# A change to a kernel

A Trainium2 kernel in Tile for eight cores. Each change is traced through the code before it is run; then its result is given, and at the end why.

## The reference

~~~python
import numpy as np
import jax
import jax.numpy as jnp
def _softmax(x, axis=-1):
    return jax.nn.softmax(x, axis=axis)
def _gelu(x):
    return jax.nn.gelu(x, approximate=True)
def _silu(x):
    return jax.nn.silu(x)
def _sigmoid(x):
    return jax.nn.sigmoid(x)
def _layernorm(x, axis=-1, eps=1e-05):
    m = jnp.mean(x, axis=axis, keepdims=True)
    v = jnp.var(x, axis=axis, keepdims=True)
    return (x - m) / jnp.sqrt(v + eps)
def _scatter_add(tgt, idx, src, axis=0):
    return tgt.at[idx].add(src)
def _segment_sum(src, seg, n):
    return jax.ops.segment_sum(src, seg, n)
kernel_name = 'mk_sandwich_d1_jaxref_r4_343e3b'
def setup_float32(seed: int=0):
    np.random.seed(seed)
    _w = jnp.asarray
    def _L0_attn_setup():
        import jax, jax.numpy as jnp
        import numpy as np
        H = 16
        G = 4
        THETA = 10000.0
        def _rope(x, cos, sin):
            x0 = x[..., ::2]
            x1 = x[..., 1::2]
            r0 = x0 * cos - x1 * sin
            r1 = x0 * sin + x1 * cos
            return jnp.stack([r0, r1], axis=-1).reshape(x.shape)
        key = jax.random.key(0)
        ks = jax.random.split(key, 5)
        B, S, D = (2, 512, 256)
        return {'x': jax.random.normal(ks[0], (B, S, D), jnp.float32), 'Wq': jax.random.normal(ks[1], (D, D), jnp.float32) * 0.02, 'Wk': jax.random.normal(ks[2], (D, D // G), jnp.float32) * 0.02, 'Wv': jax.random.normal(ks[3], (D, D // G), jnp.float32) * 0.02, 'Wo': jax.random.normal(ks[4], (D, D), jnp.float32) * 0.02}
    _L0_attn_in = _L0_attn_setup()
    def _L0_ffn_setup():
        import jax, jax.numpy as jnp
        import numpy as np
        THRESH_FACTOR = 0.7
        def ternary_quantize(w):
            delta = THRESH_FACTOR * jnp.mean(jnp.abs(w))
            return jnp.where(w > delta, 1.0, jnp.where(w < -delta, -1.0, 0.0)).astype(w.dtype)
        key = jax.random.key(0)
        k1, k2, k3 = jax.random.split(key, 3)
        B, S, D_IN, D_OUT = (8, 1024, 256, 256)
        inp = {'input': jax.random.normal(k1, (B, S, D_IN), dtype=jnp.float32), 'weight': jax.random.normal(k2, (D_OUT, D_IN), dtype=jnp.float32) * (1.0 / np.sqrt(D_IN)), 'alpha': jnp.ones((1,), dtype=jnp.float32), 'bias': jax.random.normal(k3, (D_OUT,), dtype=jnp.float32) * (1.0 / np.sqrt(D_IN))}
        return inp
    _L0_ffn_in = _L0_ffn_setup()
    _d = {'L0_attn_x': _L0_attn_in['x'], 'L0_attn_Wq': _L0_attn_in['Wq'], 'L0_attn_Wk': _L0_attn_in['Wk'], 'L0_attn_Wv': _L0_attn_in['Wv'], 'L0_attn_Wo': _L0_attn_in['Wo'], 'L0_ffn_weight': _L0_ffn_in['weight'], 'L0_ffn_alpha': _L0_ffn_in['alpha'], 'L0_ffn_bias': _L0_ffn_in['bias']}
    _x0 = _d['L0_attn_x']
    _d['L0_attn_x'] = jax.random.normal(jax.random.fold_in(jax.random.key(0), 1), (8, 1024, 256), dtype=_x0.dtype)
    del _x0
    return _d
def reference_float32(L0_attn_x, L0_attn_Wq, L0_attn_Wk, L0_attn_Wv, L0_attn_Wo, L0_ffn_weight, L0_ffn_alpha, L0_ffn_bias):
    def _L0_attn_ref(x, Wq, Wk, Wv, Wo):
        import jax, jax.numpy as jnp
        import numpy as np
        H = 16
        G = 4
        THETA = 10000.0
        def _rope(x, cos, sin):
            x0 = x[..., ::2]
            x1 = x[..., 1::2]
            r0 = x0 * cos - x1 * sin
            r1 = x0 * sin + x1 * cos
            return jnp.stack([r0, r1], axis=-1).reshape(x.shape)
        B, S, D = x.shape
        hd = D // H
        Hkv = H // G
        q = x @ Wq
        k = x @ Wk
        v = x @ Wv
        k = jnp.repeat(k.reshape(B, S, Hkv, hd), G, axis=2)
        v = jnp.repeat(v.reshape(B, S, Hkv, hd), G, axis=2)
        inv = 1.0 / THETA ** (jnp.arange(0, D, 2, dtype=jnp.float32) / D)
        ang = jnp.arange(S, dtype=jnp.float32)[:, None] * inv[None, :]
        q = _rope(q, jnp.cos(ang)[None], jnp.sin(ang)[None])
        angk = ang[:, :hd // 2]
        k = _rope(k, jnp.cos(angk)[None, :, None, :], jnp.sin(angk)[None, :, None, :])
        q = q.reshape(B, S, H, hd).transpose(0, 2, 1, 3)
        k = k.transpose(0, 2, 1, 3)
        v = v.transpose(0, 2, 1, 3)
        scores = jnp.einsum('bhqd,bhkd->bhqk', q, k) / jnp.sqrt(jnp.float32(D))
        p = jax.nn.softmax(scores, axis=-1)
        o = jnp.einsum('bhqk,bhkd->bhqd', p, v)
        o = o.transpose(0, 2, 1, 3).reshape(B, S, D)
        return o @ Wo
    def _L0_ffn_ref(input, weight, alpha, bias):
        import jax, jax.numpy as jnp
        import numpy as np
        THRESH_FACTOR = 0.7
        def ternary_quantize(w):
            delta = THRESH_FACTOR * jnp.mean(jnp.abs(w))
            return jnp.where(w > delta, 1.0, jnp.where(w < -delta, -1.0, 0.0)).astype(w.dtype)
        w_ternary = ternary_quantize(weight)
        w_eff = w_ternary * alpha
        out = jnp.einsum('bsd,od->bso', input, w_eff) + bias
        return out
    x = L0_attn_x
    x = x + _layernorm(_L0_attn_ref(_layernorm(x, axis=-1), L0_attn_Wq, L0_attn_Wk, L0_attn_Wv, L0_attn_Wo), axis=-1)
    x = x + _layernorm(_L0_ffn_ref(_layernorm(x, axis=-1), L0_ffn_weight, L0_ffn_alpha, L0_ffn_bias), axis=-1)
    return x
_drawn_inputs = setup_float32
def setup_float32(seed=0):
    import zlib
    import numpy as np
    out = dict(_drawn_inputs(seed))
    spreads = {}
    factors = {'L0_attn_Wq': 3.738, 'L0_attn_Wk': 3.697, 'L0_ffn_bias': 8.0}
    for name, (base, spread) in spreads.items():
        noise = np.random.default_rng([zlib.crc32(name.encode()), seed]).standard_normal(out[name].shape)
        drawn = base * np.exp(spread * noise) if base else spread * noise
        out[name] = jnp.asarray(drawn.astype(out[name].dtype))
    for name, factor in factors.items():
        out[name] = (out[name] * factor).astype(out[name].dtype)
    return out
def setup_inputs():
    return {k: jnp.asarray(v).astype(jnp.bfloat16) for k, v in setup_float32(0).items()}
def reference(**inputs):
    out = reference_float32(**{k: v.astype(jnp.float32) for k, v in inputs.items()})
    return jax.tree.map(lambda v: v.astype(jnp.bfloat16), out)
~~~

## The kernel

This version passes the check below.

~~~python
import numpy as np
import ml_dtypes
from concourse import mybir
B, S, D = 8, 1024, 256
H, G, HKV, HD = 16, 4, 4, 16
NT = 8
CHUNKS = [(0, 2), (2, 4), (4, 6), (6, 7), (7, 8)]
LAG = 1
AF = mybir.ActivationFunctionType
ALU = mybir.AluOpType
AX = mybir.AxisListType
def input_shard_spec():
    return {"L0_attn_x": (("core_a", "core_b", "hbm"), None, None)}
def _tables():
    inv = (1.0 / np.power(np.float32(10000.0), np.arange(0, D, 2, dtype=np.float32) / np.float32(D))).astype(np.float32)
    tok = np.arange(S).reshape(128, NT).T.reshape(-1)
    ang = (tok.astype(np.float32)[:, None] * inv[None, :]).astype(np.float32).astype(np.float64)
    cos, sin = np.cos(ang), np.sin(ang)
    sign = np.where(np.arange(HD) % 2 == 0, -1.0, 1.0)
    q = np.zeros((128, HKV, S))
    for g in range(HKV):
        for hh in range(G):
            f = (g * G + hh) * (HD // 2) + np.arange(HD) // 2
            q[hh * 32:hh * 32 + 16, g] = cos[:, f].T
            q[hh * 32 + 16:hh * 32 + 32, g] = (sin[:, f] * sign[None, :]).T
    k = np.zeros((128, S))
    f = np.arange(HD) // 2
    for g in range(HKV):
        k[g * 16:g * 16 + 16] = cos[:, f].T
        k[64 + g * 16:64 + g * 16 + 16] = (sin[:, f] * sign[None, :]).T
    rep = np.zeros((128, HKV, 128))
    for g in range(HKV):
        for c in range(128):
            rep[g * 16 + c % 16, g, c] = 1.0
            rep[64 + g * 16 + c % 16, g, c] = 1.0
    bf = ml_dtypes.bfloat16
    return q.astype(bf), k.astype(bf), rep.astype(bf), np.eye(128).astype(bf)
def kernel(tc, ins, outs):
    nc = tc.nc
    bf, f32 = mybir.dt.bfloat16, mybir.dt.float32
    qtab_np, ktab_np, rep_np, id_np = _tables()
    qtab_d = nc.inline_tensor(qtab_np, name="qtab")
    ktab_d = nc.inline_tensor(ktab_np, name="ktab")
    rep_d = nc.inline_tensor(rep_np, name="rep")
    id_d = nc.inline_tensor(id_np, name="ident")
    x_d = ins["L0_attn_x"]
    out_d = outs[0]
    groups = [list(range(8))]
    ET = mybir.EngineType
    PE, DVE, ACT, POOL = ET.PE, ET.DVE, ET.Activation, ET.Pool
    import contextlib
    with contextlib.ExitStack() as es:
        cst = es.enter_context(tc.sbuf_pool(name="cst", bufs=1))
        wk = es.enter_context(tc.sbuf_pool(name="wk", bufs=4))
        pp = es.enter_context(tc.sbuf_pool(name="pp", bufs=7))
        sp = es.enter_context(tc.psum_pool(name="sp", bufs=2))
        avp = es.enter_context(tc.psum_pool(name="avp", bufs=1))
        mp = es.enter_context(tc.psum_pool(name="mp", bufs=1))
        x_sb = cst.tile([128, NT, D], bf, name="x_sb")
        xv = x_d[0].rearrange("(p t) d -> p t d", p=128)
        ident = cst.tile([128, 128], bf, name="ident")
        wk_raw = cst.tile([128, 2, 64], bf, name="wk_raw")
        wq_raw = cst.tile([128, 2, D], bf, name="wq_raw")
        ktab = cst.tile([128, S], bf, name="ktab_sb")
        rep = cst.tile([128, HKV, 128], bf, name="rep_sb")
        qtab = cst.tile([128, HKV, S], bf, name="qtab_sb")
        wv = cst.tile([128, 2, 64], bf, name="wv")
        wo = cst.tile([128, 2, D], bf, name="wo")
        fw = cst.tile([128, 2, D], bf, name="fw")
        bias = cst.tile([128, D], bf, name="bias")
        alpha = cst.tile([128, 1], bf, name="alpha")
        warm = cst.tile([128, 1], f32, name="warm")
        eps = cst.tile([128, 1], f32, name="eps")
        nc.vector.memset(eps[:], 1e-5)
        def wview(k):
            return ins[k][:, :].rearrange("(j p) n -> p j n", p=128)
        c0 = CHUNKS[0][1] * 128
        nc.scalar.dma_start(out=wk_raw[:], in_=wview("L0_attn_Wk"))
        nc.scalar.dma_start(out=wq_raw[:], in_=wview("L0_attn_Wq"))
        nc.scalar.activation(warm[:], eps[:], AF.Sqrt)
        nc.gpsimd.dma_start(out=ident[:], in_=id_d[:])
        nc.sync.dma_start(out=x_sb[:, 0:2], in_=xv[:, 0:2])
        nc.sync.dma_start(out=x_sb[:, 2:4], in_=xv[:, 2:4])
        nc.sync.dma_start(out=ktab[:], in_=ktab_d[:])
        nc.sync.dma_start(out=rep[:], in_=rep_d[:])
        nc.sync.dma_start(out=qtab[:, 0, 0:c0], in_=qtab_d[:, 0, 0:c0])
        nc.sync.dma_start(out=x_sb[:, 4:6], in_=xv[:, 4:6])
        nc.sync.dma_start(out=x_sb[:, 6:8], in_=xv[:, 6:8])
        nc.sync.dma_start(out=wv[:], in_=wview("L0_attn_Wv"))
        nc.sync.dma_start(out=qtab[:, 1:, 0:c0], in_=qtab_d[:, 1:, 0:c0])
        nc.sync.dma_start(out=qtab[:, :, c0:], in_=qtab_d[:, :, c0:])
        nc.sync.dma_start(out=wo[:], in_=wview("L0_attn_Wo"))
        nc.sync.dma_start(out=fw[:], in_=wview("L0_ffn_weight"))
        nc.sync.dma_start(out=bias[:], in_=ins["L0_ffn_bias"][None, :].to_broadcast([128, D]))
        nc.sync.dma_start(out=alpha[:], in_=ins["L0_ffn_alpha"][None, :].to_broadcast([128, 1]))
        nhalf = cst.tile([128, 8], f32, name="nhalf")
        nc.vector.memset(nhalf[:], -0.5)
        vext = cst.tile([128, NT, HKV, 17], bf, name="vext")
        nc.vector.memset(vext[:, :, :, 16:17], 1.0)
        onesm = cst.tile([128, 128], f32, name="onesm")
        nc.vector.memset(onesm[:], 0.7 / (D * D))
        wkk = cst.tile([128, 2, 2, 64], bf, name="wkk")
        wqq = [cst.tile([128, 2, G, 2, HD], bf, name=f"wqq{g}") for g in range(HKV)]
        def stack_k():
            nc.gpsimd.tensor_copy(wkk[:, :, 0], wk_raw[:])
            for e in range(2):
                nc.gpsimd.tensor_copy(wkk[:, :, 1].rearrange("p j (c e) -> p j c e", e=2)[:, :, :, e],
                                      wk_raw[:].rearrange("p j (c e) -> p j c e", e=2)[:, :, :, 1 - e])
        def stack_q(g):
            for j in range(2):
                wq_v = wq_raw[:, j, g * 64:(g + 1) * 64].rearrange("p (h c) -> p h c", c=HD)
                nc.gpsimd.tensor_copy(wqq[g][:, j, :, 0], wq_v)
                for e in range(2):
                    nc.gpsimd.tensor_copy(wqq[g][:, j, :, 1].rearrange("p h (c e) -> p h c e", e=2)[:, :, :, e],
                                          wq_v.rearrange("p h (c e) -> p h c e", e=2)[:, :, :, 1 - e])
        xnT = cst.tile([128, 2, S], bf, name="xnT")
        krep = cst.tile([128, HKV, S], bf, name="krep")
        qrot = cst.tile([128, HKV, S], bf, name="qrot")
        def bank(big, dt, shape):
            n = int(np.prod(shape))
            per = 512 if dt == f32 else 1024
            if big == 2:
                t = avp.tile([128, per], dt, name="av")
            elif big:
                t = sp.tile([128, 3 * per], dt, name="s_ps")
            else:
                t = mp.tile([128, per], dt, name="m_ps")
            v = t[:, 0:n]
            if len(shape) == 2:
                v = v.rearrange("p (a b) -> p a b", a=shape[0])
            if len(shape) == 3:
                v = v.rearrange("p (a b c) -> p a b c", a=shape[0], b=shape[1])
            return v
        sd0 = []
        def rstd_act(mv, n, nm):
            sd = wk.tile([128, n], f32, name=f"sd{nm}")
            nc.scalar.activation(sd[:], mv[:, :, 1], AF.Sqrt, bias=eps[:, 0:1])
            sd0.append(sd)
            r = wk.tile([128, n], f32, name=f"r{nm}")
            nc.vector.reciprocal(r[:], sd[:])
            return r
        def rstd_pool(mv, n, nm):
            ve = wk.tile([128, n], f32, name=f"ve{nm}")
            nc.gpsimd.tensor_scalar(ve[:], mv[:, :, 1], 1e-5, 1.0, ALU.add, ALU.mult)
            r = wk.tile([128, n], f32, name=f"rp{nm}")
            nc.gpsimd.tensor_tensor(r[:], ve[:], nhalf[:, 0:n], ALU.pow)
            return r
        def stats(srcs, nm):
            n = len(srcs)
            st = wk.tile([128, n, 6], f32, name=f"st_{nm}")
            mv = wk.tile([128, n, 2], f32, name=f"mv_{nm}")
            for i, s in enumerate(srcs):
                nc.vector.bn_stats(st[:, i], s)
            for i, s in enumerate(srcs):
                nc.vector.bn_aggr(mv[:, i], st[:, i])
            return mv
        def q_proj(g, t0, t1, big=False):
            n = (t1 - t0) * 128
            cs = slice(t0 * 128, t1 * 128)
            q_ps = bank(big, f32, [n])
            for j in range(2):
                nc.tensor.matmul(q_ps, lhsT=wqq[g][:, j].rearrange("p h a c -> p (h a c)"),
                                 rhs=xnT[:, j, cs], start=j == 0, stop=j == 1)
            nc.vector.tensor_tensor(qrot[:, g, cs], q_ps, qtab[:, g, cs], ALU.mult)
        kp = cst.tile([128, S], bf, name="kp")
        def k_rep(g, t0, t1, act, big):
            cs = slice(t0 * 128, t1 * 128)
            kr_ps = bank(big, f32, [(t1 - t0) * 128])
            nc.tensor.matmul(kr_ps, lhsT=rep[:, g], rhs=kp[:, cs], start=True, stop=True)
            if act:
                nc.scalar.copy(krep[:, g, cs], kr_ps)
            else:
                nc.vector.tensor_copy(krep[:, g, cs], kr_ps)
        def v_proj(t0, n):
            v_ps = bank(0, f32, [n, 64])
            for i in range(n):
                t = t0 + i
                for j in range(2):
                    nc.tensor.matmul(v_ps[:, i], lhsT=xnT[:, j, t * 128:(t + 1) * 128], rhs=wv[:, j], start=j == 0, stop=j == 1)
            nc.vector.tensor_copy(vext[:, t0:t0 + n, :, 0:16], v_ps.rearrange("p t (g c) -> p t g c", g=HKV))
        xc = cst.tile([128, NT, D], f32, name="xc")
        mvs = {}
        fr = {}
        FB = {0: 1, 2: 2, 4: 0, 6: 2}
        def f_st(t0):
            st = wk.tile([128, 2, 6], f32, name=f"st_x{t0}")
            for i in range(2):
                nc.vector.bn_stats(st[:, i], x_sb[:, t0 + i])
            fr[t0] = st
        def f_ag(t0):
            mv = cst.tile([128, 2, 2], f32, name=f"mv_x{t0}")
            for i in range(2):
                nc.vector.bn_aggr(mv[:, i], fr[t0][:, i])
                mvs[t0 + i] = mv[:, i, 0:1]
            fr[t0] = rstd_act(mv, 2, f"x{t0}") if t0 == 0 else rstd_pool(mv, 2, f"x{t0}")
        def f_xn(t0):
            fr[t0] = [fr[t0]]
            for i in range(2):
                t = t0 + i
                xn = wk.tile([128, D], bf, name="xn")
                nc.vector.tensor_scalar(xn[:], x_sb[:, t], mvs[t], fr[t0][0][:, i:i + 1], ALU.subtract, ALU.mult)
                fr[t0].append(xn)
        def f_tr(t0):
            xT_ps = bank(FB[t0], bf, [2, 256])
            for i in range(2):
                for j in range(2):
                    nc.tensor.transpose(xT_ps[:, j, i * 128:(i + 1) * 128], fr[t0][1 + i][:, j * 128:(j + 1) * 128], ident[:])
            fr[t0] = xT_ps
        def f_copy(t0):
            nc.vector.tensor_copy(xnT[:, :, t0 * 128:(t0 + 2) * 128], fr[t0])
        def f_kmm(t0):
            cs = slice(t0 * 128, (t0 + 2) * 128)
            k_ps = bank(2 if t0 == 0 else FB[t0], f32, [256])
            for j in range(2):
                nc.tensor.matmul(k_ps, lhsT=wkk[:, j].rearrange("p a c -> p (a c)"), rhs=xnT[:, j, cs], start=j == 0, stop=j == 1)
            fr[t0] = k_ps
        def f_kmul(t0):
            cs = slice(t0 * 128, (t0 + 2) * 128)
            nc.vector.tensor_tensor(kp[:, cs], fr[t0], ktab[:, cs], ALU.mult)
        def k_rep2(t0, where):
            cs = slice(t0 * 128, (t0 + 2) * 128)
            kr_ps = bank(where, f32, [2, 256])
            for g in range(2):
                nc.tensor.matmul(kr_ps[:, g], lhsT=rep[:, g], rhs=kp[:, cs], start=True, stop=True)
            for g in range(2):
                nc.vector.tensor_copy(krep[:, g, cs], kr_ps[:, g])
        woc = cst.tile([128, 2, D], bf, name="woc")
        wT = cst.tile([128, 2, D], bf, name="wT")
        bc = cst.tile([128, D], f32, name="bc")
        def centre(dst, src, nm):
            n = src.shape[1]
            sm = wk.tile([128, n], f32, name=f"sm{nm}")
            nc.vector.tensor_reduce(sm[:], src, axis=AX.X, op=ALU.add)
            nc.vector.tensor_scalar(sm[:], sm[:], 1.0 / D, None, ALU.mult)
            for j in range(n):
                nc.vector.tensor_scalar(dst[:, j], src[:, j], sm[:, j:j + 1], None, ALU.subtract)
        tern = []
        def ternary():
            rs = wk.tile([128, 1], f32, name="rs")
            nc.vector.tensor_reduce(rs[:], fw[:].rearrange("p a b -> p (a b)"), axis=AX.X, op=ALU.add, apply_absolute_value=True)
            d_ps = bank(False, f32, [1])
            nc.tensor.matmul(d_ps, lhsT=onesm[:], rhs=rs[:], start=True, stop=True)
            dl = wk.tile([128, 2], f32, name="dl")
            nc.vector.tensor_copy(dl[:, 0:1], d_ps)
            nc.vector.tensor_scalar(dl[:, 1:2], d_ps, -1.0, None, ALU.mult)
            al = wk.tile([128, 1], f32, name="al")
            nc.vector.tensor_copy(al[:], alpha[:])
            ta = wk.tile([128, 2, D], bf, name="ta")
            tb = wk.tile([128, 2, D], bf, name="tb")
            nc.vector.tensor_scalar(ta[:], fw[:], dl[:, 0:1], al[:, 0:1], ALU.is_gt, ALU.mult)
            nc.vector.tensor_scalar(tb[:], fw[:], dl[:, 1:2], al[:, 0:1], ALU.is_lt, ALU.mult)
            nc.vector.tensor_tensor(ta[:], ta[:], tb[:], ALU.subtract)
            tern.append(ta)
        def ternary2():
            ta = tern[0]
            w_ps = bank(False, bf, [2, D])
            for jo in range(2):
                for ji in range(2):
                    nc.tensor.transpose(w_ps[:, ji, jo * 128:(jo + 1) * 128], ta[:, jo, ji * 128:(ji + 1) * 128], ident[:])
            wt = wk.tile([128, 2, D], bf, name="wt")
            nc.vector.tensor_copy(wt[:], w_ps)
            centre(wT, wt[:], "t")
        res = cst.tile([128, NT, D], bf, name="res")
        on = cst.tile([128, NT, D], bf, name="on")
        items = []
        group_of = {}
        for ci, (t0, t1) in enumerate(CHUNKS):
            kpb = 4 // (t1 - t0)
            gps = [(0, 1), (2, 3)] if ci == 0 else [(g,) for g in range(HKV)]
            for gp in gps:
                for k0 in range(0, NT, kpb):
                    for g in gp:
                        for h in range(G):
                            items.append((ci, g, h, list(range(k0, k0 + kpb))))
                for g in gp:
                    group_of[ci, g] = gp
        batches = [items[0:3], items[3:6], items[6:8]] + [items[i:i + 3] for i in range(8, len(items), 3)]
        live = {}
        def scores(b):
            its = batches[b]
            s_ps = sp.tile([128, 3, 512], f32, name="s_ps")
            for k in range(4):
                for i, (ci, g, h, ks) in enumerate(its):
                    t0, t1 = CHUNKS[ci]
                    n = (t1 - t0) * 128
                    if k < len(ks):
                        nc.tensor.matmul(s_ps[:, i, k * n:(k + 1) * n], lhsT=krep[32 * h:32 * h + 32, g, ks[k] * 128:(ks[k] + 1) * 128],
                                         rhs=qrot[32 * h:32 * h + 32, g, t0 * 128:t1 * 128], start=True, stop=True)
            live[b] = s_ps
        def expo(b):
            p_sb = pp.tile([128, 3, 512], bf, name="p_sb")
            m = len(batches[b])
            nc.scalar.activation(p_sb[:, 0:m], live[b][:, 0:m], AF.Exp, scale=1.0 / 16.0)
            live[b] = p_sb
        avs = {}
        def opens(b, i):
            ci, g, h, ks = batches[b][i]
            return h == 0 and ks[0] == 0 and g == group_of[ci, g][0]
        def av(b, i):
            ci, g, h, ks = batches[b][i]
            gp = group_of[ci, g]
            t0, t1 = CHUNKS[ci]
            nq = t1 - t0
            nh = G * len(gp)
            hh = (g - gp[0]) * G + h
            n = nq * 128
            if opens(b, i):
                avs[ci, gp] = avp.tile([128, 512], f32, name="av")
            avv = avs[ci, gp][:, 0:nq * nh * 17].rearrange("p (t h c) -> p t h c", t=nq, h=nh)
            for k, kt in enumerate(ks):
                for q in range(nq):
                    first = kt == 0 and hh == 0 and q == 0
                    last = kt == NT - 1 and hh == nh - 1 and q == nq - 1
                    nc.tensor.matmul(avv[:, q, hh], lhsT=live[b][:, i, k * n + q * 128:k * n + (q + 1) * 128], rhs=vext[:, kt, g],
                                     start=first, stop=last, skip_group_check=True)
            if last:
                rc = wk.tile([128, nq, nh, 1], f32, name=f"rc{nq}")
                nc.vector.reciprocal(rc[:], avv[:, :, :, 16:17])
                nc.vector.tensor_tensor(on[:, t0:t1, gp[0] * 64:(gp[-1] + 1) * 64].rearrange("p t (h c) -> p t h c", h=nh),
                                        avv[:, :, :, 0:16], rc[:].to_broadcast([128, nq, nh, 16]), ALU.mult)
        def post(t, n, big, part=None):
            rstd = rstd_act if big else rstd_pool
            st = {}
            ts = range(n)
            def s1():
                onT = wk.tile([128, n, 2, 128], bf, name=f"onT{n}")
                o_ps = bank(big, bf, [n, 2, 128])
                for i in ts:
                    for j in range(2):
                        nc.tensor.transpose(o_ps[:, i, j], on[:, t + i, j * 128:(j + 1) * 128], ident[:])
                nc.vector.tensor_copy(onT[:], o_ps)
                st["onT"] = onT
            def s2(i):
                if i == 0:
                    st["y"] = bank(big, f32, [n, D])
                y_ps = st["y"]
                for j in range(2):
                    nc.tensor.matmul(y_ps[:, i], lhsT=st["onT"][:, i, j], rhs=woc[:, j], start=j == 0, stop=j == 1)
                if i < n - 1:
                    return
                mv = stats([y_ps[:, i] for i in ts], f"y{n}")
                r = rstd(mv, n, f"y{n}")
                st["xb"] = wk.tile([128, n, D], bf, name=f"xb{n}")
                st["x1"] = wk.tile([128, n, D], f32, name=f"x1{n}")
                for i in ts:
                    nc.vector.scalar_tensor_tensor(st["xb"][:, i], y_ps[:, i], r[:, i:i + 1], xc[:, t + i], ALU.mult, ALU.add)
                for i in ts:
                    nc.vector.scalar_tensor_tensor(st["x1"][:, i], y_ps[:, i], r[:, i:i + 1], x_sb[:, t + i], ALU.mult, ALU.add)
            def s3():
                t_ps = bank(big, bf, [n, 2, 128])
                for i in ts:
                    for j in range(2):
                        nc.tensor.transpose(t_ps[:, i, j], st["xb"][:, i, j * 128:(j + 1) * 128], ident[:])
                xT = wk.tile([128, n, 2, 128], bf, name=f"xT{n}")
                nc.vector.tensor_copy(xT[:], t_ps)
                st["xT"] = xT
                mv = stats([st["xb"][:, i] for i in ts], f"w{n}")
                st["r2"] = rstd(mv, n, f"w{n}")
            def s4(i):
                if i == 0:
                    st["z"] = bank(big, f32, [n, D])
                z_ps = st["z"]
                for j in range(2):
                    nc.tensor.matmul(z_ps[:, i], lhsT=st["xT"][:, i, j], rhs=wT[:, j], start=j == 0, stop=j == 1)
                if i < n - 1:
                    return
                z = wk.tile([128, n, D], f32, name=f"z{n}")
                for i in ts:
                    nc.vector.scalar_tensor_tensor(z[:, i], z_ps[:, i], st["r2"][:, i:i + 1], bc[:], ALU.mult, ALU.add)
                mv = stats([z[:, i] for i in ts], f"z{n}")
                r = rstd(mv, n, f"z{n}")
                for i in ts:
                    nc.vector.scalar_tensor_tensor(res[:, t + i], z[:, i], r[:, i:i + 1], st["x1"][:, i], ALU.mult, ALU.add)
            return [s1] + [lambda i=i: s2(i) for i in ts] + [s3] + [lambda i=i: s4(i) for i in ts]
        lst = {}
        def last_early(t):
            o_ps = bank(0, bf, [128])
            nc.tensor.transpose(o_ps, on[:, t, 0:128], ident[:])
            lst["T"] = wk.tile([128, 2, 128], bf, name="onTl")
            nc.vector.tensor_copy(lst["T"][:, 0], o_ps)
        def rstd_sq(src, nm):
            junk = wk.tile([128, D], bf, name="junk")
            ss = wk.tile([128, 1], f32, name=f"ss{nm}")
            nc.scalar.activation(junk[:], src, AF.Square, accum_out=ss[:])
            sd = wk.tile([128, 1], f32, name=f"sl{nm}")
            nc.scalar.activation(sd[:], ss[:], AF.Sqrt, bias=eps[:, 0:1], scale=1.0 / D)
            r = wk.tile([128, 1], f32, name=f"rl{nm}")
            nc.vector.reciprocal(r[:], sd[:])
            return r
        def last_y0():
            lst["y"] = bank(1, f32, [D])
            nc.tensor.matmul(lst["y"], lhsT=lst["T"][:, 0], rhs=woc[:, 0], start=True, stop=False)
        def last(t):
            o_ps = bank(0, bf, [128])
            nc.tensor.transpose(o_ps, on[:, t, 128:256], ident[:])
            nc.vector.tensor_copy(lst["T"][:, 1], o_ps)
            y_ps = lst["y"]
            nc.tensor.matmul(y_ps, lhsT=lst["T"][:, 1], rhs=woc[:, 1], start=False, stop=True)
            r = rstd_sq(y_ps, "y")
            xb = wk.tile([128, D], bf, name="xbl")
            nc.vector.scalar_tensor_tensor(xb[:], y_ps, r[:, 0:1], xc[:, t], ALU.mult, ALU.add)
            t_ps = bank(0, bf, [2, 128])
            for j in range(2):
                nc.tensor.transpose(t_ps[:, j], xb[:, j * 128:(j + 1) * 128], ident[:])
            xT = wk.tile([128, 2, 128], bf, name="xTl")
            nc.vector.tensor_copy(xT[:], t_ps)
            r2 = rstd_sq(xb[:], "w")
            z_ps = bank(1, f32, [D])
            for j in range(2):
                nc.tensor.matmul(z_ps, lhsT=xT[:, j], rhs=wT[:, j], start=j == 0, stop=j == 1)
            x1 = wk.tile([128, D], f32, name="x1l")
            nc.vector.scalar_tensor_tensor(x1[:], y_ps, r[:, 0:1], x_sb[:, t], ALU.mult, ALU.add)
            z = wk.tile([128, D], f32, name="zl")
            nc.vector.scalar_tensor_tensor(z[:], z_ps, r2[:, 0:1], bc[:], ALU.mult, ALU.add)
            r = rstd_sq(z[:], "z")
            nc.vector.scalar_tensor_tensor(res[:, t], z[:], r[:, 0:1], x1[:], ALU.mult, ALU.add)
        def send(t0, t1):
            n = (t1 - t0) * D
            ev = cst.tile([128, 8, n], bf, name=f"ev{t0}")
            src = res[:, t0:t1].rearrange("p t d -> p (t d)")
            with tc.collective(replica_groups=groups, shared_outs=[ev[:]], sems=1) as cc:
                (recv,) = cc.sems
                inc = cc.remote_dma_broadcast_einops(ev[:], src, remote_sem=recv, repeat="R p f -> S p R f")
                cc.wait_inc(recv, inc, acquire=[ev[:]])
            ov = out_d.rearrange("r (p t) d -> p r t d", p=128)
            nc.sync.dma_start(out=ov[:, :, t0:t1], in_=ev[:].rearrange("p r (t d) -> p r t d", d=D))
        nb = len(batches)
        start_of = {}
        for b, its in enumerate(batches):
            for ci, g, h, ks in its:
                start_of.setdefault((ci, g), b)
        bg = {}
        def at(b, fn):
            bg.setdefault(min(max(b, 0), nb - 1), []).append(fn)
        for i, fn in enumerate([
            lambda: q_proj(2, 0, 2), lambda: k_rep(2, 0, 4, False, False), lambda: k_rep(2, 4, 8, False, False),
            lambda: q_proj(3, 0, 2), lambda: k_rep(3, 0, 4, False, False), lambda: k_rep(3, 4, 8, False, False),
            lambda: q_proj(0, 2, 4), lambda: q_proj(1, 2, 4), ternary, lambda: q_proj(2, 2, 4), lambda: q_proj(3, 2, 4), ternary2,
        ]):
            at(6 + i + (i > 8), fn)
        at(9, lambda: centre(woc, wo[:], "o"))
        at(11, lambda: centre(bc[:, None], bias[:, None], "b"))
        qs = [(g, t0) for t0 in (4, 6) for g in range(HKV)]
        for i, (g, t0) in enumerate(qs):
            at(start_of[1 + i // 4, 0] + (1, 2, 3, 15)[i % 4], lambda g=g, t0=t0: q_proj(g, t0, t0 + 2))
        for ci in range(len(CHUNKS) - 1):
            t0, t1 = CHUNKS[ci]
            n = t1 - t0
            b0 = start_of[ci + 1, 0] + LAG + n
            offs = (0, 1, 2, 5, 7, 8, 11) if n == 2 else (0, 1, 4, 5, 7)
            for off, s in zip(offs, post(t0, n, False)):
                at(b0 + off, s)
            at(b0 + offs[-1], lambda t0=t0, t1=t1: send(t0, t1))
        tl = CHUNKS[-1][0]
        at(nb - 2, lambda: last_early(tl))
        with tc.manual_schedule(engines={PE}):
            with tc.manual_schedule(engines={DVE, ACT, POOL}):
                stack_k()
                stack_q(0)
                f_st(0)
                f_ag(0)
                nc.scalar.activation(warm[:], sd0[0][:, 0:1], AF.Exp)
                f_xn(0)
                f_tr(0)
                f_st(2)
                f_ag(2)
                stack_q(1)
                f_copy(0)
                f_kmm(0)
                f_kmul(0)
                q_proj(0, 0, 2)
                k_rep(0, 0, 2, True, True)
                f_xn(2)
                k_rep(1, 0, 2, False, True)
                q_proj(1, 0, 2)
                f_st(4)
                scores(0)
                expo(0)
                f_tr(2)
                scores(1)
                expo(1)
                f_copy(2)
                f_ag(4)
                f_kmm(2)
                f_st(6)
                scores(2)
                expo(2)
                f_kmul(2)
                f_ag(6)
                f_xn(4)
                k_rep2(2, 2)
                f_tr(4)
                scores(3)
                expo(3)
                f_copy(4)
                f_kmm(4)
                f_xn(6)
                scores(4)
                expo(4)
                f_tr(6)
                f_kmul(4)
                k_rep2(4, 0)
                f_copy(6)
                f_kmm(6)
                scores(5)
                expo(5)
                f_kmul(6)
                v_proj(0, 4)
                k_rep2(6, 2)
                v_proj(4, 4)
                for g in range(2, HKV):
                    stack_q(g)
            tc.no_sync_barrier()
            for t in range(NT):
                nc.gpsimd.tensor_scalar(xc[:, t], x_sb[:, t], mvs[t], 1.0, ALU.subtract, ALU.mult)
            queue = []
            done_av = 0
            for b in range(5, nb):
                if b < nb - 1:
                    scores(b + 1)
                if b > 5:
                    expo(b)
                if b == nb - 1:
                    nc.scalar.activation(warm[:], live[b][:, 0, 0:1], AF.Sqrt)
                while done_av <= b - LAG:
                    queue += [(done_av, i) for i in range(len(batches[done_av]))]
                    done_av += 1
                npop = 0
                while queue:
                    qb, qi = queue[0]
                    if (opens(qb, qi) and qb == b - LAG and 0 < qb) or npop >= 5:
                        break
                    queue.pop(0)
                    npop += 1
                    av(qb, qi)
                for fn in bg.get(b, []):
                    fn()
            last_y0()
            queue += [(nb - 1, i) for i in range(len(batches[nb - 1]))]
            for qb, qi in queue:
                av(qb, qi)
            last(tl)
        send(tl, tl + 1)
~~~

## The check

Each version is built for the chip and then run in the instruction-level simulator with its race detector on. The run must end, and the outputs must be finite and agree with the reference within bounds. A version can fail by a data race, a semaphore race, a deadlock, NaN or inf, wrong values, a read of memory that it has not written, or a refusal by the build. The simulator fills memory that was never written with NaN and refuses most reads of bytes that still belong to an earlier tile. Tile gives a tile its slot at its first write; tiles of one tag take their slots in the order in which the code first writes them, while other ready work may be reordered; a deadlock over slots is found when the kernel is built. The race detector takes semaphore waits and drains, with what follows from them, as order. Queue order serves between TensorE's matmuls and transposes, except in the row-tile case below; on another engine it does not order a compute instruction's write after an earlier compute instruction's read, whatever the distance. It also counts as data races, when nothing orders them, two engines on one PSUM bank and 32-partition quadrant, reads included; two matmuls from different row tiles of one tiling mode into one bank and quadrant; and two Pool instructions in which different Q7 cores both read or both write the same 16 partitions, the cores being counted from each operand's start partition. A wait on an engine's compute instruction covers its earlier compute instructions. Most reads of SBUF or PSUM bytes last written under another tensor's name are refused, padding included.

## Change 1, to the kernel above

~~~diff
--- before.py
+++ after.py
@@ -52,7 +52,7 @@
     with contextlib.ExitStack() as es:
         cst = es.enter_context(tc.sbuf_pool(name="cst", bufs=1))
         wk = es.enter_context(tc.sbuf_pool(name="wk", bufs=4))
-        pp = es.enter_context(tc.sbuf_pool(name="pp", bufs=7))
+        pp = es.enter_context(tc.sbuf_pool(name="pp", bufs=8))
         sp = es.enter_context(tc.psum_pool(name="sp", bufs=2))
         avp = es.enter_context(tc.psum_pool(name="avp", bufs=1))
         mp = es.enter_context(tc.psum_pool(name="mp", bufs=1))
@@ -293,6 +293,7 @@
             nc.scalar.activation(p_sb[:, 0:m], live[b][:, 0:m], AF.Exp, scale=1.0 / 16.0)
             live[b] = p_sb
         avs = {}
+        now = [0]
         def opens(b, i):
             ci, g, h, ks = batches[b][i]
             return h == 0 and ks[0] == 0 and g == group_of[ci, g][0]
@@ -318,6 +319,8 @@
                 nc.vector.reciprocal(rc[:], avv[:, :, :, 16:17])
                 nc.vector.tensor_tensor(on[:, t0:t1, gp[0] * 64:(gp[-1] + 1) * 64].rearrange("p t (h c) -> p t h c", h=nh),
                                         avv[:, :, :, 0:16], rc[:].to_broadcast([128, nq, nh, 16]), ALU.mult)
+                if gp[-1] == HKV - 1:
+                    chunk_done(ci)
         def post(t, n, big, part=None):
             rstd = rstd_act if big else rstd_pool
             st = {}
@@ -432,27 +435,28 @@
         bg = {}
         def at(b, fn):
             bg.setdefault(min(max(b, 0), nb - 1), []).append(fn)
-        for i, fn in enumerate([
-            lambda: q_proj(2, 0, 2), lambda: k_rep(2, 0, 4, False, False), lambda: k_rep(2, 4, 8, False, False),
-            lambda: q_proj(3, 0, 2), lambda: k_rep(3, 0, 4, False, False), lambda: k_rep(3, 4, 8, False, False),
-            lambda: q_proj(0, 2, 4), lambda: q_proj(1, 2, 4), ternary, lambda: q_proj(2, 2, 4), lambda: q_proj(3, 2, 4), ternary2,
-        ]):
-            at(6 + i + (i > 8), fn)
+        pieces = [
+            lambda: q_proj(2, 0, 2), lambda: k_rep(2, 0, 4, False, False), lambda: q_proj(3, 0, 2),
+            lambda: k_rep(3, 0, 4, False, False), lambda: k_rep(2, 4, 8, False, False), lambda: k_rep(3, 4, 8, False, False),
+        ]
+        pieces += [lambda g=g: q_proj(g, 2, 4) for g in range(HKV)] + [ternary, ternary2]
+        pieces += [lambda g=g, t0=t0: q_proj(g, t0, t0 + 2) for t0 in (4, 6) for g in range(HKV)]
         at(9, lambda: centre(woc, wo[:], "o"))
         at(11, lambda: centre(bc[:, None], bias[:, None], "b"))
-        qs = [(g, t0) for t0 in (4, 6) for g in range(HKV)]
-        for i, (g, t0) in enumerate(qs):
-            at(start_of[1 + i // 4, 0] + (1, 2, 3, 15)[i % 4], lambda g=g, t0=t0: q_proj(g, t0, t0 + 2))
-        for ci in range(len(CHUNKS) - 1):
+        due = {}
+        free_at = [0]
+        def chunk_done(ci):
             t0, t1 = CHUNKS[ci]
             n = t1 - t0
-            b0 = start_of[ci + 1, 0] + LAG + n
-            offs = (0, 1, 2, 5, 7, 8, 11) if n == 2 else (0, 1, 4, 5, 7)
-            for off, s in zip(offs, post(t0, n, False)):
-                at(b0 + off, s)
-            at(b0 + offs[-1], lambda t0=t0, t1=t1: send(t0, t1))
+            if ci == len(CHUNKS) - 1:
+                return
+            plan = zip(*(((1, 2, 3, 6, 8, 9), (1, 2, 4, 1, 2, 3)) if n == 2 else ((1, 2, 5, 6), (1, 3, 1, 2))))
+            base = max(now[0], free_at[0] - 1)
+            for (off, hold), s in zip(plan, post(t0, n, False)):
+                due.setdefault(base + off, []).append((s, hold))
+                last_b = base + off
+            due.setdefault(last_b + 3, []).append((lambda: send(t0, t1), 0))
         tl = CHUNKS[-1][0]
-        at(nb - 2, lambda: last_early(tl))
         with tc.manual_schedule(engines={PE}):
             with tc.manual_schedule(engines={DVE, ACT, POOL}):
                 stack_k()
@@ -497,13 +501,15 @@
                 f_xn(6)
                 scores(4)
                 expo(4)
-                f_tr(6)
                 f_kmul(4)
                 k_rep2(4, 0)
+                f_tr(6)
+                scores(5)
+                expo(5)
                 f_copy(6)
                 f_kmm(6)
-                scores(5)
-                expo(5)
+                scores(6)
+                expo(6)
                 f_kmul(6)
                 v_proj(0, 4)
                 k_rep2(6, 2)
@@ -515,25 +521,39 @@
                 nc.gpsimd.tensor_scalar(xc[:, t], x_sb[:, t], mvs[t], 1.0, ALU.subtract, ALU.mult)
             queue = []
             done_av = 0
-            for b in range(5, nb):
+            for b in range(6, nb):
+                now[0] = b
                 if b < nb - 1:
                     scores(b + 1)
-                if b > 5:
+                if b > 6:
                     expo(b)
                 if b == nb - 1:
                     nc.scalar.activation(warm[:], live[b][:, 0, 0:1], AF.Sqrt)
                 while done_av <= b - LAG:
                     queue += [(done_av, i) for i in range(len(batches[done_av]))]
                     done_av += 1
+                todo = due.pop(b, [])
+                take = not todo and b >= free_at[0] and pieces and (b < 12 or b % 2 == 0)
                 npop = 0
                 while queue:
                     qb, qi = queue[0]
-                    if (opens(qb, qi) and qb == b - LAG and 0 < qb) or npop >= 5:
+                    wide = CHUNKS[batches[qb][qi][0]][1] - CHUNKS[batches[qb][qi][0]][0]
+                    if (opens(qb, qi) and qb > b - LAG - wide and 0 < qb < nb - 4) or npop >= (3 if take or todo else 5):
                         break
                     queue.pop(0)
                     npop += 1
                     av(qb, qi)
+                for fn, hold in todo:
+                    fn()
+                    free_at[0] = max(free_at[0], b + hold)
+                if take:
+                    pieces.pop(0)()
                 for fn in bg.get(b, []):
+                    fn()
+                if b == nb - 2:
+                    last_early(tl)
+            for k in sorted(due):
+                for fn, _ in due[k]:
                     fn()
             last_y0()
             queue += [(nb - 1, i) for i in range(len(batches[nb - 1]))]
~~~

### Trace

**Step 1. Hunks in order.**
- `pp` goes from 7 to 8 slots of `p_sb` (3·512·2 = 3072 B each).
- `now = [0]` is new, and `av` calls `chunk_done(ci)` after writing `on`.
- The fixed `at(...)` plan becomes `pieces` (20 functions, all using tag `m_ps`, one slot) plus `due`, filled by `chunk_done`, and `free_at`, raised in the main loop.
- Prologue: `f_tr(6)` (tag `av`) moves after `k_rep2(4, 0)`, `scores(5)/expo(5)` move before `f_copy(6)`, and `scores(6)/expo(6)` are added.
- The main loop starts at 6, pops 3 or 5 AV items, delays openings, runs `todo` and `pieces`, then `last_early`; leftovers of `due` are drained.

**Step 2. Space and names.** In bytes, `cst` comes to 98,880, of which the five `ev` tiles take 32,768. One `wk` set is 18,432 for large tiles plus 1,952 for small ones padded to 32 B; times 4 that is 81,536. `pp` is 24,576. The total is 204,992 of about 212,992 usable (the Trainium skill's SBUF page gives roughly 208 KiB on trn2), so it fits. `chunk_done`, `due` and `free_at` all exist before the first `av` call. Its `t0, t1` are locals of each call, so the `send` lambda binds correctly. The plan has 6 entries for n = 2 (s1, s2×2, s3, s4×2) and 4 for n = 1, so `zip` drops nothing.

**Step 3. Prologue: does a moved read precede its write, or can fixed orders cycle?** Items 0–7 use k tiles 0–1, 8–15 tiles 2–3, 16–23 tiles 4–5, 24–31 tiles 6–7. Batch 5 is items 14–16 and batch 6 is 17–19; both need krep g0 tiles 4–5, written by `k_rep2(4, 0)`, now ahead of both. Batch 8 (23–25) first needs tiles 6–7; its scores come at b=7, after `k_rep2(6, 2)`.
- Tag `m_ps`: `f_tr(4)`, `f_kmm(4)`, `k_rep2(4)`, each emitted after the previous tile's last reader.
- Tag `av`: `k_rep2(2)`, `f_tr(6)`, read by `f_copy(6)`, then `f_kmm(6)`, `f_kmul(6)`, `k_rep2(6)`.
- `s_ps`, two slots: scores(5) needs expo(3) and scores(6) needs expo(4), both earlier. expo(6) takes the seventh of 8 `p_sb` slots.

Every wait points backwards in emission order.

**Step 4. First trips of the AV queue.** Available items at trip b are 3b−1. At b=6 there are 17, and 3 are popped. Pieces are taken on b=6..11, so P (items popped) is 3, 6, 9, 12, 15, 18. b=12 gives 21, 13→26, 14→29, 15→34. Item 32 opens with qb=11 and is allowed from b=14. Question: does expo(b) ever want the slot of batch b−8 before its AVs are emitted? It needs P(b−1) ≥ 3b−22. At b=8 batch 0 ended at b=6; at b=12 the need is 14 against 18; at b=14, 20 against 26. The backlog only shrinks afterwards: b=30 needs 68 and has 80; b=46 needs 116 and has 128; b=62 needs 164 and has 176. No slot wait points forwards.

**Step 5. Early pieces against their readers.** b=6 q2(0–2), 7 krep2(0–4), 8 q3, 9 krep3(0–4), 10 krep2(4–8), 11 krep3(4–8). Item 32 (g2) is in batch 11, scored at b=10; item 36 (g3) in batch 12, scored at b=11; item 48 (g2, tile 4) in batch 16, scored at b=15. Then q(0..3, 2–4) go at 12, 14, 16, 18; chunk 1 starts in batch 21, scored at b=20. `ternary` is at 20 and `ternary2` at 22. Every writer precedes its reader.

**Step 6. Chunk 0's post.** P continues 16→37, 17→42, 18→45, 19→50, 20→53, 21→58, 22→61. At b=23 item 64 (qb 21 > 20) blocks, P=64, and item 63 calls `chunk_done(0)`. Due: s1 24, s2 25 and 26, s3 29, s4 31 and 32, send 35. `wT` was built at 22 and `woc` at 9. The dangerous window is s2(0)→s2(1) and s4(0)→s4(1): another `m_ps` user between them on TensorE's fixed order would wait on a slot whose release comes later on that queue. Nothing lies between 25 and 26, nor 31 and 32, since `take` requires `not todo`.

**Step 7. Middle trips.** b=24..29: P 67, 70, 73, 78, 80, 80. b=30 takes q0(4–6), and `free_at` is 30. 36, 38, 40 take q1..q3(4–6); 42 takes q0(6–8). Chunk 2's groups start in batches 43, 48, 53, 59, scored at 42, 47, 52, 58, so all are in time. Item 127 pops at b=43: s2 at 45/46, s4 at 51/52, send 55. q1, q2, q3(6–8) fall at 50, 56, 58; chunk 3's groups are scored at 63, 66, 68, 71. The 50 slot lies between s3 (49) and s4(0) (51), where no `m_ps` tile is half written.

**Step 8. Can the posts of chunks 2 and 3 interleave?** This is the place where `base` might fall inside a pair. P: 62→181, 63→186, 64→191, 65→192, so `chunk_done(2)` is at 65: s2 67/68, s3 71, s4 73/74, send 77. Then 66→195, 67→198, 68→200, 69→205, 70→208, 71→211, 72→215, 73→216, 74→219, 75→224. Item 223 pops at 75, one trip after s4(1) at 74, which set `free_at` to 77. `base = max(75, 76) = 76`: s1 77, s2 78, s3 81, s4 82, send 85. The pairs stay whole; chunk 3 has n=1 and no split pair.

**Step 9. Last trips.** nb = 86. Item 224 opens at b=77 (qb 75), 232 at 79, 240 at 82; item 248 (qb 83) is not below `nb - 4` = 82, so it opens at 84. P: 80→239, 81→240. Item 239 finishes g1 of chunk 4 at 81, so `on[:, 7, 0:128]` is written in code before `last_early` at 84. b=84→251, 85→254, and the tail does 254–255. `due` is empty after 85. `chunk_done(4)` returns at once.

**Step 10. PSUM hazards.** `av` keeps one open group per bank and item order is unchanged, so the `start` on the first matmul still precedes the rest. Score row tiles still have one bank per item, and a bank changes row tile only after its `expo` has read it. The Trainium skill's PSUM page warns that any two engines on one bank and quadrant collide; each new use of `m_ps` or `av` is a fresh tile whose first write waits for the old tile's readers.

**Step 11. Weighing.** No forward wait, late producer or space overrun was found. The riskiest access is the `m_ps` tile shared across s4(0)/s4(1) of chunk 2 while chunk 3 finishes; `base = max(now[0], free_at[0] - 1)`, with item 223 popping at 75, closes it. A pass is expected.

Verdict before the run: it passes the check (chance of passing: 88 in 100).

### Result

The version passed the check.

## Why change 1 passed

A near version produced NaN or inf:

~~~text
concourse.bass_interp.WorkerFailure: Worker process crashed during simulation: 1 (exit code 1), 2 (exit code 1), 3 (exit code 1), 4 (exit code 1), 5 (exit code 1), 6 (exit code 1), 7 (exit code 1), 8 (exit code 1)
Worker 1 raised bass_rust.NonfiniteError: m_ps_924 has 32768 nan elements, 50%
(The other workers' errors are in this exception's `raised`, and on stderr.)
~~~

From that version to this one (the hunks that bear on the fault; one other is left out):

~~~diff
--- before.py
+++ after.py
@@ -319,4 +320,6 @@
                 nc.vector.tensor_tensor(on[:, t0:t1, gp[0] * 64:(gp[-1] + 1) * 64].rearrange("p t (h c) -> p t h c", h=nh),
                                         avv[:, :, :, 0:16], rc[:].to_broadcast([128, nq, nh, 16]), ALU.mult)
+                if gp[-1] == HKV - 1:
+                    chunk_done(ci)
         def post(t, n, big, part=None):
             rstd = rstd_act if big else rstd_pool
@@ -433,25 +436,26 @@
         def at(b, fn):
             bg.setdefault(min(max(b, 0), nb - 1), []).append(fn)
-        for i, fn in enumerate([
+        pieces = [
             lambda: q_proj(2, 0, 2), lambda: k_rep(2, 0, 4, False, False), lambda: q_proj(3, 0, 2),
             lambda: k_rep(3, 0, 4, False, False), lambda: k_rep(2, 4, 8, False, False), lambda: k_rep(3, 4, 8, False, False),
-            lambda: q_proj(0, 2, 4), lambda: q_proj(1, 2, 4), ternary, lambda: q_proj(2, 2, 4), lambda: q_proj(3, 2, 4), ternary2,
-        ]):
-            at(6 + i + (i > 8), fn)
+        ]
+        pieces += [lambda g=g: q_proj(g, 2, 4) for g in range(HKV)] + [ternary, ternary2]
+        pieces += [lambda g=g, t0=t0: q_proj(g, t0, t0 + 2) for t0 in (4, 6) for g in range(HKV)]
         at(9, lambda: centre(woc, wo[:], "o"))
         at(11, lambda: centre(bc[:, None], bias[:, None], "b"))
-        qs = [(g, t0) for t0 in (4, 6) for g in range(HKV)]
-        for i, (g, t0) in enumerate(qs):
-            at(start_of[1 + i // 4, 0] + (0, 1, 2, 15)[i % 4], lambda g=g, t0=t0: q_proj(g, t0, t0 + 2))
-        for ci in range(len(CHUNKS) - 1):
+        due = {}
+        free_at = [0]
+        def chunk_done(ci):
             t0, t1 = CHUNKS[ci]
             n = t1 - t0
-            b0 = start_of[ci + 1, 0] + 3
-            offs = (0, 1, 2, 5, 7, 8, 11) if n == 2 else (0, 1, 4, 5, 7)
-            for off, s in zip(offs, post(t0, n, False)):
-                at(b0 + off, s)
-            at(b0 + offs[-1], lambda t0=t0, t1=t1: send(t0, t1))
+            if ci == len(CHUNKS) - 1:
+                return
+            plan = zip(*(((1, 2, 3, 6, 8, 9), (1, 2, 4, 1, 2, 3)) if n == 2 else ((1, 2, 5, 6), (1, 3, 1, 2))))
+            base = max(now[0], free_at[0] - 1)
+            for (off, hold), s in zip(plan, post(t0, n, False)):
+                due.setdefault(base + off, []).append((s, hold))
+                last_b = base + off
+            due.setdefault(last_b + 3, []).append((lambda: send(t0, t1), 0))
         tl = CHUNKS[-1][0]
-        at(nb - 2, lambda: last_early(tl))
         with tc.manual_schedule(engines={PE}):
             with tc.manual_schedule(engines={DVE, ACT, POOL}):
@@ -519,4 +523,5 @@
             done_av = 0
             for b in range(6, nb):
+                now[0] = b
                 if b < nb - 1:
                     scores(b + 1)
@@ -528,14 +533,26 @@
                     queue += [(done_av, i) for i in range(len(batches[done_av]))]
                     done_av += 1
+                todo = due.pop(b, [])
+                take = not todo and b >= free_at[0] and pieces and (b < 12 or b % 2 == 0)
                 npop = 0
                 while queue:
                     qb, qi = queue[0]
                     wide = CHUNKS[batches[qb][qi][0]][1] - CHUNKS[batches[qb][qi][0]][0]
-                    if (opens(qb, qi) and qb > b - LAG - wide and 0 < qb < nb - 4) or npop >= (3 if b in bg else 5):
+                    if (opens(qb, qi) and qb > b - LAG - wide and 0 < qb < nb - 4) or npop >= (3 if take or todo else 5):
                         break
                     queue.pop(0)
                     npop += 1
                     av(qb, qi)
+                for fn, hold in todo:
+                    fn()
+                    free_at[0] = max(free_at[0], b + hold)
+                if take:
+                    pieces.pop(0)()
                 for fn in bg.get(b, []):
+                    fn()
+                if b == nb - 2:
+                    last_early(tl)
+            for k in sorted(due):
+                for fn, _ in due[k]:
                     fn()
             last_y0()
~~~

The easiest place to break is the first post step, which transposes `on` before the last attention item has written it. Tile orders a read only after writes emitted earlier. Here the transposes emitted first find memory that was never written, which the check's rules fill with NaN.

The near version fixed the step by trip: `b0 = start_of[ci + 1, 0] + 3`, which is 21 + 3 = 24 for chunk 0. Its queue popped `3 if b in bg else 5`. That gives 27 items after trip 14, 32 after 15, 41 after 18, 51 after 20, 60 after 23 and 63 after 24. Items count from 0, so item 63, which ends group (2, 3) and writes `on` columns 128 to 255, was one short when s1 ran.

The likely tile is `o_ps`: its 512 bf16 columns on 128 partitions are 65,536 elements. The unwritten `j` = 1 blocks are 32,768 of them, the message's 50%. The message names only `m_ps_924`, so the match rests on this count.

The passing version calls `chunk_done(ci)` right after the multiply that writes `on`, when `gp[-1] == HKV - 1`. It schedules s1 at `base + off`, with `base` at least `now[0]` and the first `off` 1. Item 63 pops at trip 23 and s1 runs at 24; at another pop rate both trips would move, but s1 would still come at least one trip later.

The trace in hindsight. The forecast was right. Step 6 decided it: item 63 calls `chunk_done(0)` at trip 23 and s1 follows at 24.

Step 4 is false in "The backlog only shrinks afterwards": available minus popped is 80 − 78 = 2 at trip 27 and 86 − 80 = 6 at trip 29. Its slot comparisons still hold.

Step 11 names the `m_ps` pair of chunk 2 as the riskiest access; the near run shows the early read of `on` to be the tighter one. The trace gives the timing that closes it, but asks that question only for `last_early`, in step 9, and not for s1. The result settles the doubts over slot order, space and interleaved posts; the chip was not run.

To carry over. When a change alters how fast a queue of producers drains, recount for each consumer set at a fixed trip whether the last producer is emitted before it; a consumer scheduled from the producer's own completion needs no such count.
